# A change to a kernel

A Trainium2 kernel in Tile. Each change is traced through the code before it is run; then its result is given, and at the end why.

## The inputs

The reference program's inputs, by name, type and shape:

~~~text
L0_attn_x: float32 [2, 1024, 128]
L0_attn_ln_scale: float32 [128]
L0_attn_ln_bias: float32 [128]
L0_attn_wq: float32 [128, 128]
L0_attn_wk: float32 [128, 128]
L0_attn_wv: float32 [128, 128]
L0_ffn_gate_W: float32 [128, 8]
L0_ffn_W1: float32 [8, 128, 64]
L0_ffn_b1: float32 [8, 64]
L0_ffn_W2: float32 [8, 64, 128]
L0_ffn_b2: float32 [8, 128]
L0_ffn_Ws1: float32 [128, 64]
L0_ffn_bs1: float32 [64]
L0_ffn_Ws2: float32 [64, 128]
L0_ffn_bs2: float32 [128]
L0_ffn_route_scale: float32 []
L1_attn_Wq: float32 [128, 1024]
L1_attn_Wk: float32 [128, 512]
L1_attn_Wv: float32 [128, 512]
L1_attn_Wo: float32 [1024, 128]
L1_ffn_scale: float32 [128]
L1_ffn_gate_w: float32 [16, 128]
L1_ffn_gate_b: float32 [16]
L1_ffn_mlp1_w: float32 [16, 256, 128]
L1_ffn_mlp1_b: float32 [16, 256]
L1_ffn_mlp2_w: float32 [16, 128, 128]
L1_ffn_mlp2_b: float32 [16, 128]
~~~

## The kernel

This version passes the check below. Parts that the changes do not touch are left out, as marked.

~~~python
import math
from collections import Counter, defaultdict
from itertools import islice
from contextlib import ExitStack, contextmanager
import concourse.bass as bass
import concourse.tile as tile
from concourse import mybir
from concourse.masks import make_identity
F32 = mybir.dt.float32
F32R = mybir.dt.float32r
I32 = mybir.dt.int32
AF = mybir.ActivationFunctionType
ALU = mybir.AluOpType
AX = mybir.AxisListType
PE = mybir.EngineType.PE
PSUM = bass.MemoryType.PSUM
DRAM = bass.MemoryType.DRAM
D = 128
B = 2
T = 1024
NCHUNK = 4
CH = 512
TPC = 4
ORDER = """
# ... lines 25 to 28 left out
APART = (3, 7, 14, 15, 22, 23, 26, 27, 30, 31)
INV_SQRT_D = 1.0 / float(D) ** 0.5
def cols(t, w=128):
    return slice(t * w, (t + 1) * w)
def run(*gens):
    for g in gens:
        for _ in g:
            pass
class Side:
    def __init__(self, net=None):
        self.q = []
        self.net = net
    def add(self, gen):
        self.q.append(gen)
    def step(self, n=1):
        while n > 0 and self.q:
            with ExitStack() as ctx:
                if self.net is not None:
                    for ins in self.net.marks.values():
                        ctx.enter_context(self.net.tc.issue_after(ins.ins))
                if next(self.q[0], self) is self:
                    self.q.pop(0)
                else:
                    n -= 1
    def drain(self):
        while self.q:
            self.step()
class Net:
    def __init__(self, tc, aps):
        self.tc = tc
        self.nc = tc.nc
        self.a = aps
    def pool(self, ctx, name, bufs=1, space=None, side=None):
        kw = {} if space is None else {"space": space}
        if space is not DRAM:
            kw["reuse_waits"] = "tile"
        if side is not None:
            kw["side"] = side
        return ctx.enter_context(self.tc.tile_pool(name=name, bufs=bufs, **kw))
    def setup(self, ctx):
        nc = self.nc
        self.marks = {}
        self.fronts = set()
        self.nx = Counter()
        self.psu = None
        self.early = True
        self.const = self.pool(ctx, "const")
        self.small = self.pool(ctx, "small", 4)
        self.tok = self.pool(ctx, "tok", 2)
        self.hl = self.pool(ctx, "hl", 1)
        self.dram = self.pool(ctx, "dram", 2, DRAM)
        self.pst = self.pool(ctx, "pst", 3, PSUM)
        self.psy = self.pool(ctx, "psy", 1, PSUM)
        self.x = [self.const.tile([128, TPC, D], F32, name=f"x_{c}") for c in range(NCHUNK)]
        xin = self.a["x"].rearrange("(c t p) d -> c p t d", p=128, t=TPC)
        self.load_x = lambda c: nc.sync.dma_start(out=self.x[c], in_=xin[c])
        self.load_x(0)
        self.load_x(1)
        self.ident = self.const.tile([128, 128], F32, name="ident")
        make_identity(nc, self.ident)
        ones = self.tok.tile([128, CH], F32, tag="xT", name="ones")
        nc.vector.memset(ones, 1.0)
        self.zero = self.const.tile([128, 1], F32, name="zero")
        nc.vector.memset(self.zero, 0.0)
        self.ones_r = self.const.tile([128, 128], F32R, name="ones_r")
        nc.vector.tensor_copy(self.ones_r, ones[:, 0:128])
        self.ones = ones
    def pt(self, shape, name):
        return self.pst.tile(shape, F32, tag="t", name=name)
    def rsqrt(self, v, n, name):
        nc = self.nc
        y = self.small.tile([128, n], F32, tag="rsy", name=f"rs_{name}")
        w = self.small.tile([128, n], F32, tag="rsw", name=f"rw_{name}", bufs=1)
        nc.vector.tensor_single_scalar(w.bitcast(I32), v.bitcast(I32), 1, ALU.logical_shift_right)
        nc.vector.tensor_scalar(y.bitcast(I32), w.bitcast(I32), -1.0, float(0x5F3759DF), ALU.mult, ALU.add)
        for _ in range(3):
            nc.vector.tensor_mul(w, y, y)
            nc.vector.scalar_tensor_tensor(w, w, -0.5, v, ALU.mult, ALU.mult)
            nc.vector.scalar_tensor_tensor(y, w, 1.5, y, ALU.add, ALU.mult)
        return y
    def stats(self, srcs, name):
        nc = self.nc
        n = len(srcs)
        st = self.small.tile([128, n, nc.vector.BN_STATS_DIM], F32, tag="bnst", name=f"bs_{name}", bufs=1)
        mv = self.small.tile([128, n, 2], F32, tag="bnmv", name=f"mv_{name}", bufs=2)
        for i, src in enumerate(srcs):
            nc.vector.bn_stats(st[:, i, :], src)
            nc.vector.bn_aggr(mv[:, i, :], st[:, i, :])
            if i % 2 == 1:
                yield
        return mv
    def layer_norm(self, dsts, srcs, name, mul=1.0, eps=1e-5):
        nc = self.nc
        n = len(srcs)
        mv = yield from self.stats(srcs, name)
        v = self.small.tile([128, n], F32, tag="rsv", name=f"rv_{name}")
        nc.vector.tensor_scalar(v, mv[:, :, 1], mul, eps, ALU.mult, ALU.add)
        rs = self.rsqrt(v, n, name)
        yield
        for i in range(n):
            nc.vector.tensor_scalar(
                dsts[i], srcs[i], mv[:, i, 0:1], rs[:, i : i + 1], ALU.subtract, ALU.mult
            )
            if i % 2 == 1:
                yield
    def split(self, dst, src, lo=None):
        nc = self.nc
        k = nc.scalar.copy(dst[0], src)
        self.low_part = (lo or nc.vector).tensor_sub(dst[1], src, dst[0].bitcast(F32))
        return k
    def mm3(self, out, lhs, rhs, start=True, stop=True):
        for i, (l, r) in enumerate(((0, 0), (0, 1), (1, 0))):
            self.nc.tensor.matmul(out, lhsT=lhs[l], rhs=rhs[r], start=start and i == 0, stop=stop and i == 2)
    def transposes(self, dst, src):
        for t in range(TPC):
            self.nc.tensor.transpose(dst[:, cols(t)], src[:, t, :], self.ident)
    def attn0(self, ctx, cb, side_plan):
        nc, a = self.nc, self.a
        NG = 4
        wp = self.pool(ctx, "a0w")
        self.hot_r = wp.tile([128, CH], F32R, name="hot_r")
        nc.vector.tensor_copy(self.hot_r, self.ones)
        big = [self.pool(cb, "a0b0", side="right"), self.pool(ctx, "a0b1")]
        wk = self.pool(ctx, "a0wk", 2)
        ptp = self.pool(ctx, "a0pt", 8)
        ps_s = self.ps_s = self.pool(ctx, "a0s", 2, PSUM)
        def weight(name):
            return [wp.tile([128, 128], F32, name=name)] + [
                wp.tile([128, 128], F32R, name=f"{name}{i}") for i in range(2)
            ]
        wq, wk_, wq0, wk0 = (weight(x) for x in ("wq", "wk", "wq0s", "wk0s"))
        wv = wp.tile([128, 128], F32, name="wv")
        lnT = wp.tile([128, 2], F32, name="lnT")
        hm = wp.tile([128, 5], F32, name="hmask")
        mexp = [wp.tile([128, TPC, 128], F32R, name=f"mexp{i}") for i in range(2)]
        id_r = [wp.tile([128, 128], F32R, name=f"id_r{i}") for i in range(2)]
        lnsb = wp.tile([128, 2, D], F32, name="lnsb")
        ld = nc.sync.dma_start
        zero = self.zero
        ld(out=wq0[0], in_=a["a0wq0"])
        ld(out=wk0[0], in_=a["a0wk0"])
        ld(out=lnT, in_=a["a0lnT"])
        ld(out=hm, in_=a["hmask"])
        ld(out=wk_[0], in_=a["a0wk"])
        ld(out=wq[0], in_=a["a0wq"])
        ld(out=wv, in_=a["a0wv"])
        self.load_x(2)
        self.load_x(3)
        for w in (wq0, wk0):
            self.split(w[1:], w[0], nc.gpsimd)
        KS = [big[b].tile([128, NG, T], F32R, name=f"KS_{b}") for b in range(B)]
        V = [[big[b].tile([128, 4, 16, 32], F32, name=f"V_{b}_{i}") for i in range(2)] for b in range(B)]
        scratch = {}
        for k, c in [(0, 0), (1, 0), (1, 1), (0, 1), (1, 2), (1, 3), (0, 2), (0, 3)]:
            scratch[c, k] = self.dram.tile([NG, 4, 32, CH], F32, tag="a0d", name=f"{'qk'[k]}d_{c}", bufs=8)
        def ones_rows(cks):
            for c, k in cks:
                nc.sync.dma_start(out=scratch[c, k][:, :, 24:32, :], in_=self.hot_r.bitcast(F32))
            yield
        run(ones_rows(scratch))
# ... lines 189 to 192 left out
        def constants():
            with behind("lo"):
                for b in range(B):
                    for i in range(2):
                        nc.gpsimd.memset(V[b][i][:, :, :, 8:9], 1.0)
                nc.gpsimd.tensor_copy(id_r[0], self.ident)
                nc.gpsimd.tensor_scalar_mul(id_r[1], self.ident, hm[:, 4:5])
            for x in mexp:
                nc.scalar.copy(x.rearrange("p t r -> p (t r)"), zero.to_broadcast([128, CH]))
            yield
        xns, xTs = {}, {}
        after = {}
        def behind(name):
            return self.tc.issue_after(after[name].ins)
        def ln_stats(cs):
            n = TPC * len(cs)
            st = self.small.tile([128, n, nc.vector.BN_STATS_DIM], F32, tag="bnst", name=f"bs_a0_{cs[0]}", bufs=1)
            mv = self.small.tile([128, n, 2], F32, tag="bnmv", name=f"mv_a0_{cs[0]}", bufs=2)
            for i, c in enumerate(cs):
                for t in range(TPC):
                    k = i * TPC + t
                    nc.vector.bn_stats(st[:, k, :], self.x[c][:, t, :])
                    nc.vector.bn_aggr(mv[:, k, :], st[:, k, :])
                yield mv
        def ln_scale(cs, mv):
            n = TPC * len(cs)
            v = self.small.tile([128, n], F32, tag="rsv", name=f"rv_a0_{cs[0]}")
            nc.vector.tensor_scalar(v, mv[:, :, 1], 1.000001, 1e-11, ALU.mult, ALU.add)
            rs = self.rsqrt(v, n, f"a0_{cs[0]}")
            nm = self.small.tile([128, n], F32, tag="rsn", name=f"rn_a0_{cs[0]}", bufs=2)
            after["nm"] = nc.vector.scalar_tensor_tensor(nm, mv[:, :, 0], -1.0, rs, ALU.mult, ALU.mult)
            for i, c in enumerate(cs):
                lnp[c] = (mv, rs, nm, i * TPC)
        lnp = {}
        def prep_xn(c, act=range(TPC)):
            mv, rs, nm, k = lnp[c]
            xn = xns[c] = self.tok.tile([128, TPC, D], F32, tag="xn", name=f"xn0_{c}")
# ... lines 230 to 239 left out
        def prep_x0(c):
            tp = self.pt([128, CH], f"tp0_{c}")
            self.transposes(tp, xns[c])
            xT = self.tok.tile([128, CH], F32, tag="xT", name=f"xT0_{c}")
            xh = [self.hl.tile([128, CH], F32R, tag=f"fh{k}", name=f"xT{k}_{c}", bufs=3) for k in range(2)]
            self.marks["L"] = nc.scalar.activation(xh[0], tp, AF.Identity, bias=lnT[:, 1:2], scale=lnT[:, 0:1])
            nc.vector.tensor_scalar(xT, tp, lnT[:, 0:1], lnT[:, 1:2], ALU.mult, ALU.add)
            after["x"] = nc.vector.tensor_sub(xh[1], xT, xh[0].bitcast(F32))
            xTs[c] = (xT, xh)
            yield
        def prep_x(c, lo=None):
            tp = self.pt([128, CH], f"tp0_{c}")
            self.transposes(tp, xns[c])
            xT = self.tok.tile([128, CH], F32, tag="xT", name=f"xT0_{c}")
            self.marks["L"] = nc.scalar.activation(xT, tp, AF.Identity, bias=lnT[:, 1:2], scale=lnT[:, 0:1])
            yield
            xh = [self.hl.tile([128, CH], F32R, tag=f"fh{k}", name=f"xT{k}_{c}", bufs=3) for k in range(2)]
            self.marks["L"] = self.split(xh, xT, lo)
            after["lo"] = self.low_part
            xTs[c] = (xT, xh)
            yield
        def prep_q(c):
            p = self.pt([128, CH], f"pq_{c}")
            self.mm3(p, wq[1:], xTs[c][1])
            hl = [wk.tile([128, CH], F32R, tag=f"hl{k}", name=f"q{k}_{c}", bufs=4 - k) for k in range(2)]
            self.marks["L"] = self.split(hl, p)
            store(hl, (0, 0, 1), c, 0)
            if c == 0:
                loads.append((self.u0, lambda: qload(c)))
            yield
        def qload(c):
            if c > 0:
                QM[c] = wk.tile([128, NG, CH], F32R, tag="QM", name=f"QM_{c}")
            bands(QM[c], scratch[c, 0], 0 if c else 1)
        def banded(dst, w, c, k):
            p = self.pt([128, CH], f"pb{k}_{c}")
            for l, r in ((0, 0), (1, 0)):
                nc.tensor.matmul(p, lhsT=w[1 + l], rhs=xTs[c][1][r], start=l == 0, stop=False)
            return lambda: banded_low(p, dst, w, c, k)
        def banded_low(p, dst, w, c, k):
            nc.tensor.matmul(p, lhsT=w[1], rhs=xTs[c][1][1], start=False, stop=True)
            t = wk.tile([128, CH], F32R, tag="bt", name=f"bt{k}_{c}")
            self.marks["L"] = nc.scalar.activation(t, p, AF.Identity, bias=hm[:, 2 * k + 1 : 2 * k + 2], scale=hm[:, 2 * k : 2 * k + 1])
            after["b"] = nc.vector.tensor_sub(dst, p, t.bitcast(F32))
        def store(hl, order, c, k):
            d = scratch[c, k]
            for i, w in enumerate(order):
                self.marks["D"] = nc.sync.dma_start(out=d[:, :, 8 * i : 8 * i + 8, :], in_=hl[w].bitcast(F32))
            return d
        def bands(dst, d, g0):
            nc.sync.dma_start(out=dst[:, g0:].bitcast(F32), in_=d[g0:].rearrange("g j r t -> (j r) g t"))
        def prep_k(c):
            p = self.pt([128, CH], f"pk_{c}")
            self.mm3(p, wk_[1:], xTs[c][1])
            hl = [wk.tile([128, CH], F32R, tag=f"hl{k}", name=f"k{k}_{c}", bufs=4 - k) for k in range(2)]
            self.marks["L"] = self.split(hl, p)
            d = store(hl, (0, 1, 0), c, 1)
            (loads if c < 2 else late).append(
                (self.u0, lambda: bands(KS[c // 2][:, :, cols(c % 2, CH)], d, 1 if c < 2 else 0))
            )
            yield
        loads, late = [], []
        def prep_v(c):
            xT = xTs[c][0]
            p = self.pt([128, CH], f"pv_{c}")
            for t in range(TPC):
                nc.tensor.matmul(p[:, cols(t)], lhsT=xT[:, cols(t)], rhs=wv, start=True, stop=True)
            self.marks["L"] = nc.scalar.copy(
                V[c // 2][c % 2][:, :, :, 0:8], p.rearrange("p (t h d) -> p t h d", t=4, h=16)
            )
            yield
        def prep_res(c):
            xn = xns[c]
            with ExitStack() as ctx:
                ctx.enter_context(behind("lo"))
                nc.gpsimd.tensor_mul(xn, xn, lnsb[:, 0:1, :].to_broadcast([128, TPC, D]))
                nc.gpsimd.tensor_add(xn, xn, lnsb[:, 1:2, :].to_broadcast([128, TPC, D]))
                nc.gpsimd.tensor_add(self.x[c], self.x[c], xn)
            yield
        def prep_b(c, w, k, dst):
            banded(dst, w, c, k)()
            yield
        def weights0():
            with self.tc.issue_after(self.marks["D"].ins):
                self.ffn0_weights()
            yield
        QM = {}
        mxs = {}
        sts = []
        QX = {}
        def s_unit(n, t, h, pr):
            c, g = groups[n]
            if n not in mxs:
                mxs[n] = self.small.tile([128, 2, 4, TPC], F32, tag="mx", name=f"mx_{n}", bufs=3)
            ps = ps_s.tile([128, 2, CH], F32, tag="s", name=f"s_{n}_{t}_{h}_{pr}")
            for k in range(2):
                r = slice(32 * (2 * pr + k), 32 * (2 * pr + k) + 24)
                with ExitStack() as ctx:
                    if len(sts) > 5:
                        ctx.enter_context(self.tc.issue_after(sts[-5].ins))
                    self.last_s = nc.tensor.matmul(
                        ps[:, k, :], lhsT=QM[c][r, g, cols(t)], rhs=KS[c // 2][r, g, cols(h, CH)], start=True, stop=True
                    )
                if k == 0:
                    yield
            with behind("nm"):
                self.marks["V"] = nc.vector.tensor_reduce(
                    mxs[n][:, h, 2 * pr : 2 * pr + 2, t : t + 1], ps, AX.X, ALU.max, negate=True
                )
        def dense(ps, k):
            for _ in range(k):
                nc.tensor.matmul(ps, lhsT=self.ones_r, rhs=self.hot_r, start=True, stop=True)
        def s_finish(n):
            m = mxs.pop(n)
            x = mexp[n % 2]
            nc.vector.tensor_tensor(
                x.rearrange("p t (j r) -> p j t r", j=4)[:, :, :, 24], m[:, 0], m[:, 1], ALU.min
            )
            def row():
                c, g = groups[n]
                ps = self.pt([128, CH], f"qx_{n}")
                nc.tensor.matmul(ps, lhsT=id_r[1], rhs=QM[c][:, g, :], start=True, stop=False)
                for t in range(TPC):
                    nc.tensor.matmul(ps[:, cols(t)], lhsT=x[:, t, :], rhs=id_r[0], start=False, stop=t == 3)
                QX[n] = wk.tile([128, CH], F32R, tag="QX", name=f"QX_{n}", bufs=3)
                nc.scalar.copy(QX[n], ps)
            due[now[0] + 4].append(row)
        pairs = [None, None]
        sts.clear()
        def st_unit(n, kt, j, wide=False):
            c, g = groups[n]
            if j % 2 == 0:
                pairs[0] = ptp.tile([128, 2, CH], F32, tag="pt", name=f"pt_{n}_{kt}_{j}")
                pairs[1] = ps_s.tile([128, 2, CH], F32, tag="s", name=f"stw_{n}_{kt}_{j}") if wide else None
            e = pairs[0][:, j % 2, :]
            w = pairs[1]
            ps = self.pt([128, CH], f"st_{n}_{kt}_{j}") if w is None else w[:, j % 2, :]
            sts.append(
                nc.tensor.matmul(
                    ps, lhsT=KS[c // 2][32 * j : 32 * j + 25, g, cols(kt)], rhs=QX[n][32 * j : 32 * j + 25, :],
                    start=True, stop=True,
                )
            )
            if w is None:
                self.marks["A"] = nc.scalar.activation(e, ps, AF.Exp, scale=INV_SQRT_D)
            elif j % 2 == 1:
                self.marks["A"] = nc.scalar.activation(pairs[0], w, AF.Exp, scale=INV_SQRT_D)
            return e
        avs = {}
        def av_half(n, kt, i, es):
            c, g = groups[n]
            if (kt, i) == (0, 0):
                avs[n] = self.psy.tile([128, CH], F32, tag="y", name=f"av_{n}")
            q = cols(i, 256)
            def av(j):
                return nc.tensor.matmul(
                    avs[n][cols(j, 32), q], lhsT=V[c // 2][kt // 4][:, kt % 4, 4 * g + j, :], rhs=es[j][:, q],
                    start=kt == 0 and i == 0, stop=kt == 7 and i == 1, tile_position=(0, 32 * j),
                )
            if (kt, i) == (0, 0) and n % 4 == 0:
                dense(avs[n], BURST)
            first = av(3)
            with self.tc.issue_after(first.ins):
                for j in (2, 1, 0):
                    av(j)
        def av_finish(n):
            o = wk.tile([128, CH], F32, tag="avs", name=f"avs_{n}", bufs=1)
            nc.scalar.copy(o, avs.pop(n))
            due[now[0] + 5].append(lambda: av_add(n, o))
        def av_add(n, o):
            c, g = groups[n]
            tp = self.pt([128, CH], f"avt_{n}")
            for t in range(TPC):
                nc.tensor.transpose(tp[:, cols(t)], o[:, cols(t)], self.ident)
            tv = tp.rearrange("p (m e) -> p m e", e=32)
            rz = self.small.tile([128, 16], F32, tag="rz", name=f"rz_{n}")
            nc.vector.reciprocal(rz, tv[:, :, 8])
            ov = self.small.tile([128, 16, 8], F32, tag="ov", name=f"ov_{n}", bufs=1)
            nc.vector.tensor_mul(ov, tv[:, :, 0:8], rz.unsqueeze(2).to_broadcast([128, 16, 8]))
            self.nx[("a0", c)] += 1
            xs = self.x[c][:, :, cols(g, 32)]
            nc.gpsimd.tensor_add(xs, xs, ov.rearrange("p (t h) e -> p t (h e)", t=4))
        groups = [(c, g) for c in range(NCHUNK) for g in range(NG)]
        s_stream = [(n, t, h, pr) for n in range(16) for t in range(TPC) for h in range(2) for pr in range(2)]
        s_stream[:16] = [(0, t, h, pr) for h in range(2) for t in range(TPC) for pr in range(2)]
        t_stream = [(n, kt, j) for n in range(16) for kt in range(8) for j in range(4)]
        LEAD = 19
        BURST = 5
        AVLAG = 4
        hot = self.psy.tile([128, CH], F32, tag="y", name="hot")
        manual = self.tc.manual_schedule(engines={PE})
        manual.__enter__()
        dense(hot, 20)
        for mv in ln_stats((0,)):
            ln_scale((0,), mv)
# ... lines 435 to 442 left out
        with self.tc.issue_after(self.marks["L"].ins):
            for w in (wk_, wq):
                self.split(w[1:], w[0], nc.gpsimd)
        dense(hot, 4)
        QM[0] = wk.tile([128, NG, CH], F32R, tag="QM", name="QM_0")
        low = [
# ... lines 449 to 451 left out
        for f in low:
            f()
        dense(hot, 8)
        with behind("b"), self.tc.issue_after(self.marks["L"].ins):
            ln_scale((1, 2, 3), mv)
# ... lines 457 to 480 left out
        def warm(k):
            with self.tc.issue_after(self.last_s.ins):
                dense(hot, k)
        def s_gen():
            for n, t, h, pr in s_stream:
                yield from s_unit(n, t, h, pr)
                if (t, h, pr) == (3, 1, 1):
                    s_finish(n)
                yield
# ... lines 490 to 492 left out
        def tick():
            for f in due.pop(now[0], ()):
                f()
            now[0] += 1
        at = defaultdict(list)
# ... lines 498 to 500 left out
        with manual_end(manual):
            for u in range(2 * LEAD):
                next(sg)
                self.u0 = u
                if u % 2 == 1:
                    k, *gens = lead[u // 2]
                    for g in gens:
                        side.add(islice(g, 1))
                        side.drain()
                    warm(k)
                while loads and loads[0][0] + 3 <= u:
                    with self.tc.issue_after(self.marks["D"].ins):
                        loads.pop(0)[1]()
                tick()
            while loads:
                loads.pop(0)[1]()
            es = {}
            over = False
            plan = {24: weights0, **side_plan}
            u = 0
            while at or due:
                if u in (8, 136, 264):
                    qload(u // 128 + 1)
                if u in (40, 60):
                    late.pop(0)[1]()
                if u in plan:
                    side.add(plan[u]())
                if over:
                    if u % 2 == 0:
                        side.step(2 if u % 4 == 0 else 1)
                elif u % (4 if u < 160 else 10 if u < 300 else 6) == 2 and side.q:
                    side.step()
                if u == 160:
                    assert not side.q
                if u < 9 and u % 2 == 0:
                    warm(2)
                if u < len(t_stream):
                    es[t_stream[u]] = st_unit(*t_stream[u], over)
                over = next(sg, True) is True
                for n, kt, i in at.pop(u, ()):
                    av_half(n, kt, i, [es[n, kt, j] for j in range(4)])
                    if (kt, i) == (7, 1):
                        due[now[0] + 1].append(lambda n=n: av_finish(n))
                        if n == 7:
                            cb.close()
                tick()
                u += 1
            side.drain()
    def topk(self, sc, k, E, name):
        nc = self.nc
        n = sc.shape[1]
        idx = self.idx[:, 0:E].unsqueeze(1).to_broadcast([128, n, E])
        s1 = self.small.tile([128, n, 1], F32, tag="tk1", name=f"tk1_{name}")
        eq = self.small.tile([128, n, E], F32, tag="tk2", name=f"tk2_{name}", bufs=2)
        work = self.small.tile([128, n, E], F32, tag="tk3", name=f"tk3_{name}", bufs=2)
        sel = self.small.tile([128, n, E], F32, tag="tk4", name=f"tk4_{name}", bufs=2)
        first = self.small.tile([128, n, 1], F32, tag="tk5", name=f"tk5_{name}")
        for i in range(k):
            cur = sc if i == 0 else work
            m = first if i == 0 else s1
            nc.vector.tensor_reduce(m, cur, AX.X, ALU.max)
            nc.vector.tensor_tensor(eq, cur, m.to_broadcast([128, n, E]), ALU.is_equal)
            nc.vector.tensor_mul(eq, eq, idx)
            nc.vector.tensor_reduce(s1, eq, AX.X, ALU.max)
            nc.vector.tensor_tensor(eq, eq, s1.to_broadcast([128, n, E]), ALU.is_equal)
            if i + 1 < k:
                nc.vector.scalar_tensor_tensor(work, eq, -3.0e38, cur, ALU.mult, ALU.add)
            if i == 0:
                nc.vector.tensor_copy(sel, eq)
            else:
                nc.vector.tensor_add(sel, sel, eq)
            yield
        return sel, first
    def normalise(self, w, E, name):
        nc = self.nc
        n = w.shape[1]
        s = self.small.tile([128, n, 1], F32, tag="nrm", name=f"nrm_{name}")
        nc.vector.tensor_reduce(s, w[:, :, 0:E], AX.X, ALU.add)
        nc.vector.reciprocal(s, s)
        nc.vector.tensor_mul(w[:, :, 0:E], w[:, :, 0:E], s.to_broadcast([128, n, E]))
    def ffn0_weights(self):
        nc, a = self.nc, self.a
        wp = self.f0wp
        ld = nc.sync.dma_start
        self.f0gw = wp.tile([128, 8], F32, name="f0gw")
        self.f0w1 = [wp.tile([128, 576], F32, name="f0w1")] + [wp.tile([128, 576], F32R, name=f"f0w1{i}") for i in range(2)]
        self.f0b1 = wp.tile([128, 5], F32, name="f0b1")
        self.f0w2 = wp.tile([128, 5, 128], F32, name="f0w2")
        self.f0rs = wp.tile([128, 1], F32, name="f0rs")
        self.idx = self.const.tile([128, 16], F32, name="idx")
        ld(out=self.f0w1[0], in_=a["f0w1"])
        ld(out=self.f0gw, in_=a["f0gw"])
        ld(out=self.f0b1, in_=a["f0b1"])
        ld(out=self.f0w2, in_=a["f0w2"])
        ld(out=self.f0rs, in_=a["f0rs"].to_broadcast([128, 1]))
        ld(out=self.idx, in_=a["idx"].to_broadcast([128, 16]))
        self.split(self.f0w1[1:], self.f0w1[0], nc.gpsimd)
        self.f0st = {}
    def ffn0_front(self, *cs):
        nc = self.nc
        E = 8
        n = TPC * len(cs)
        name = f"f0_{cs[0]}"
        assert all(self.nx[("a0", c)] == 4 for c in cs)
        xls = [self.tok.tile([128, TPC, D], F32, tag="xn", name=f"f0xl_{c}") for c in cs]
        yield from self.layer_norm(
            [xl[:, t, :] for xl in xls for t in range(TPC)], [self.x[c][:, t, :] for c in cs for t in range(TPC)], name
        )
        def pt(shape, name):
            if self.psu is not None:
                return self.psu.tile(shape, F32, tag="v", name=name, bufs=1)
            return self.pt(shape, name)
        xTs, xhs = [], []
        for c, xl in zip(cs, xls):
            tp = pt([128, CH], f"f0tp_{c}")
            self.transposes(tp, xl)
            xT = self.tok.tile([128, CH], F32, tag="xT", name=f"f0T_{c}")
            nc.scalar.copy(xT, tp)
            xTs.append(xT)
            yield
        for c, xT in zip(cs, xTs):
            xh = [self.hl.tile([128, CH], F32R, tag=f"fh{k}", name=f"f0x{k}_{c}", bufs=3) for k in range(2)]
            self.split(xh, xT)
            xhs.append(xh)
            yield
        lg = pt([128, n, E], f"f0lg_{cs[0]}")
        for i, xT in enumerate(xTs):
            for t in range(TPC):
                nc.tensor.matmul(lg[:, TPC * i + t, :], lhsT=xT[:, cols(t)], rhs=self.f0gw, start=True, stop=True)
        sc = self.small.tile([128, n, E], F32, tag="f0sc", name=f"sc_{name}", bufs=2)
        nc.scalar.activation(sc, lg, AF.Exp, scale=-1.0)
        yield
        nc.vector.tensor_scalar(sc, sc, 1.0, None, ALU.add)
        nc.vector.reciprocal(sc, sc)
        nc.vector.tensor_scalar(sc, sc, self.f0rs, None, ALU.mult)
        yield
        sel, _ = yield from self.topk(sc, 2, E, name)
        g = self.small.tile([128, n, E + 1], F32, tag="f0g", name=f"g_{name}", bufs=2)
        nc.vector.memset(g[:, :, E : E + 1], 1.0)
        nc.vector.tensor_mul(g[:, :, 0:E], sc, sel)
        self.normalise(g, E, name)
        yield
        for i, c in enumerate(cs):
            gp = pt([E + 1, CH], f"f0gp_{c}")
            self.transposes(gp, g[:, TPC * i : TPC * i + TPC, :])
            gT = self.hl.tile([128, CH], F32, tag="fgT", name=f"f0gT_{c}", bufs=3)
            nc.scalar.copy(gT[64 : 65 + E], gp)
            gd = self.dram.tile([E, CH], F32, tag="f0gd", name=f"f0gd_{c}", bufs=4)
            nc.sync.dma_start(out=gd, in_=gT[64 : 64 + E])
            self.f0st[c] = (xhs[i], gT, gd)
            yield
    def ffn0_up(self, c):
        nc, wk = self.nc, self.f0k
        xh, gT, gd = self.f0st[c]
        gb = [wk.tile([128, CH], F32, tag="f0gb", name=f"f0gb_{c}_{f}", bufs=4) for f in range(4)]
        for e in range(8):
            nc.sync.dma_start(
                out=gb[e // 2][cols(e % 2, 64), :], in_=gd[e : e + 1, :].to_broadcast([64, CH])
            )
        hs = []
        for f in (4, 0, 1, 2, 3):
            m = 128 if f < 4 else 64
            if self.psu is None:
                p = self.pt([128, CH], f"f0p_{c}_{f}")
            else:
                p = self.psu.tile([128, CH], F32, tag="u", name=f"f0p_{c}_{f}", bufs=3)
            self.mm3(p[:m], [w[:, 128 * f : 128 * f + m] for w in self.f0w1[1:]], xh)
            h = gT if f == 4 else wk.tile([128, CH], F32, tag="f0h", name=f"f0h_{c}_{f}", bufs=6)
# ... lines 669 to 671 left out
            hs.append((h, m if f < 4 else 73, f))
            if self.early:
                yield
        self.f0st[c] = hs
        yield
    def ffn0_down(self, c):
        nc = self.nc
        hs = self.f0st.pop(c)
        whole = self.early
        if whole:
            y = self.psy.tile([128, TPC, D], F32, tag="y", name=f"f0y_{c}")
        for t in range(TPC):
            yt = y[:, t, :] if whole else self.pt([128, D], f"f0y_{c}_{t}")
            for h, m, f in hs:
                nc.tensor.matmul(yt, lhsT=h[:m, cols(t)], rhs=self.f0w2[:m, f, :], start=f == 4, stop=f == 3)
            if not whole:
                xt = self.x[c][:, t, :]
                nc.vector.tensor_add(xt, xt, yt)
# ... lines 690 to 695 left out
    def attn1_weights(self, ctx):
# ... lines 697 to 699 left out
        self.cos = wp.tile([128, T], F32, name="cos")
        self.sin = wp.tile([128, T], F32, name="sin")
        self.cmask = wp.tile([128, CH], F32, name="cmask")
        self.bmask = wp.tile([4, 4, 1], F32, name="bmask")
        self.a1wq = [wp.tile([128, 1024], F32R, name=f"a1wq{i}") for i in range(2)]
        self.a1wk = [wp.tile([128, 512], F32R, name=f"a1wk{i}") for i in range(2)]
        self.a1wvo = [wp.tile([128, 4, 256], F32R, name=f"a1wvo{i}") for i in range(2)]
        for ws, nm, i in ((self.a1wk, "a1wk", 0), (self.a1wq, "a1wq", 0), (self.a1wq, "a1wq", 1)):
            raw = self.tok.tile([128, CH], F32, tag="xT", name=f"r_{nm}{i}")
# ... lines 709 to 712 left out
        for kv in range(4):
            raw = self.tok.tile([128, CH], F32, tag="xT", name=f"r_wvo{kv}")
# ... lines 715 to 717 left out
            p = self.pt([128, 256], f"wvo_{kv}")
            nc.tensor.matmul(p, lhsT=raw[:, 0:128], rhs=raw[:, 128:384], start=True, stop=True)
            self.split([w[:, kv, :] for w in self.a1wvo], p)
            yield
# ... lines 722 to 726 left out
    def attn1_pools(self, ctx):
        self.a1x = self.pool(ctx, "a1x", 1, side="right")
        self.a1p = self.pool(ctx, "a1p", 2, side="right")
        self.a1r = self.pool(ctx, "a1r", 2, side="right")
        self.a1k = self.pool(ctx, "a1wkp", 2, side="right")
        rp = self.pool(ctx, "a1rows", side="right")
        self.rows = [rp.tile([128, 4, 128], F32R, name=f"rows_{i}") for i in range(3)]
        self.four_r = rp.tile([128, 128], F32R, name="four_r")
        for r in self.rows:
            self.nc.gpsimd.memset(r.bitcast(F32), 0.0)
        self.nc.gpsimd.memset(self.four_r.bitcast(F32), 0.0)
        self.nc.gpsimd.tensor_copy(self.four_r[0:4], self.ones_r[0:4].bitcast(F32))
    def attn1_x(self, b):
        return [self.a1x.tile([128, 2, CH], F32R, tag=f"a1xT{k}", name=f"a1xT{k}_{b}") for k in range(2)]
    def attn1_front(self, b, xh, i):
# ... lines 742 to 744 left out
        xl = self.tok.tile([128, TPC, D], F32, tag="xn", name=f"a1xl_{c}")
        yield from self.layer_norm(
            [xl[:, t, :] for t in range(TPC)], [self.x[c][:, t, :] for t in range(TPC)], f"a1_{c}"
        )
        tp = self.pt([128, CH], f"a1tp_{c}")
        self.transposes(tp, xl)
        self.split([w[:, i, :] for w in xh], tp)
        self.fronts.add((b, i))
        yield
    def rope(self, dst, p, i, name):
        nc, wk = self.nc, self.a1r
        cs = cols(i, CH)
        A = wk.tile([128, CH], F32, tag="rA", name=f"rA_{name}", bufs=2)
        Bt = wk.tile([128, CH], F32, tag="rB", name=f"rB_{name}")
        nc.vector.tensor_mul(A, p, self.cos[:, cs])
        nc.vector.tensor_mul(Bt[0:64], p[64:128], self.sin[64:128, cs])
        nc.vector.tensor_mul(Bt[64:128], p[0:64], self.sin[0:64, cs])
        nc.gpsimd.tensor_add(A, A, Bt)
        nc.scalar.copy(dst[0], A)
        nc.gpsimd.tensor_sub(dst[1], A, dst[0].bitcast(F32))
    def attn1_proj(self, b, kv, xh):
        nc, pp = self.nc, self.a1p
        K = [pp.tile([128, T], F32R, tag=f"K{k}", name=f"K{k}_{b}_{kv}") for k in range(2)]
        Q = [pp.tile([128, 2, T], F32R, tag=f"Q{k}", name=f"Q{k}_{b}_{kv}") for k in range(2)]
        V = pp.tile([128, 8, 2, 129], F32, tag="V", name=f"V_{b}_{kv}")
# ... lines 770 to 794 left out
    def rows_apart(self, b, kv, qc):
        return 16 * b + 4 * kv + qc in APART
    def attn1_s(self, kvt, b, kv, qc, res):
        nc, wk = self.nc, self.a1k
        K, Q, V = kvt
        m = self.small.tile([128, 4], F32, tag="a1m", name=f"m_{b}_{kv}_{qc}")
        for t in range(2):
            qt = 2 * qc + t
            n = (qt + 1) * 128
            for h in range(2):
                col = m[:, 2 * h + t : 2 * h + t + 1]
                ini = -3.0e38
                for k0 in range(0, n, CH):
                    k1 = min(n, k0 + CH)
                    s = self.a1s.tile([128, CH], F32, tag="s", name=f"s_{b}_{kv}_{h}_{qt}_{k0}")
                    with ExitStack() as ctx:
                        if len(self.sts1) > 4:
                            ctx.enter_context(self.tc.issue_after(self.sts1[-4].ins))
                        nc.tensor.matmul(
                            s[:, 0 : k1 - k0], lhsT=Q[0][:, h, cols(qt)], rhs=K[0][:, k0:k1], start=True, stop=True
                        )
                    if k1 < n:
                        ini = self.small.tile([128, 1], F32, tag="pm", name=f"pm_{b}_{kv}_{h}_{qt}_{k0}")
# ... lines 818 to 823 left out
                    yield
        tp = self.pt([4, 128], f"mt_{b}_{kv}_{qc}")
        nc.tensor.transpose(tp, m, self.ident)
        if self.rows_apart(b, kv, qc):
            mb = wk.tile([128, 4, 128], F32, tag="mb", name=f"mb_{b}_{kv}_{qc}")
            nc.scalar.copy(mb[0:4, 0, :], tp)
            md = self.dram.tile([4, 128], F32, tag="a1md", name=f"md_{b}_{kv}_{qc}", bufs=4)
            nc.sync.dma_start(out=md, in_=mb[0:4, 0, :])
# ... lines 832 to 834 left out
            return
        r = self.rows[self.nx["rows"] % len(self.rows)]
        self.nx["rows"] += 1
        nc.vector.tensor_mul(r[0:4], self.bmask.to_broadcast([4, 4, 128]), tp.unsqueeze(1).to_broadcast([4, 4, 128]))
        res[(b, kv, qc)] = r
        yield
    def attn1_st(self, kvt, b, kv, qc, kt, mr):
        nc, wk = self.nc, self.a1k
        K, Q, V = kvt
        last = kt == 2 * qc + 1
        w = 128 if last else 256
        q0 = 2 * qc * 128 + 256 - w
        p = self.pt([128, 2, 256], f"st_{b}_{kv}_{qc}_{kt}")
        o = p[:, :, 256 - w :]
        apart = self.rows_apart(b, kv, qc)
        for i, (l, r) in enumerate(((0, 0), (0, 1), (1, 0))):
            k = nc.tensor.matmul(
                o, lhsT=K[l][:, cols(kt)], rhs=Q[r][:, :, q0 : q0 + w], start=i == 0, stop=apart and i == 2
            )
        self.sts1.append(k)
        self.marks["E"] = k
        mv = mr.rearrange("p (h t) q -> p h (t q)", h=2)[:, :, 256 - w :]
        if not apart:
            nc.tensor.matmul(o, lhsT=self.four_r, rhs=mv, start=False, stop=True)
        e = wk.tile([128, 2, 256], F32, tag="pt", name=f"pt_{b}_{kv}_{qc}_{kt}", bufs=4)
        if apart:
# ... lines 861 to 863 left out
        self.marks["A"] = k
        if kt >= 2 * qc:
            d = e[:, :, cols(kt - 2 * qc)]
            nc.gpsimd.affine_select(d, d, [[0, 2], [1, 128]], ALU.is_ge, 0.0, base=0, channel_multiplier=-1)
        return e
    def attn1_av(self, kvt, b, kv, qc, kt, e, acc):
        nc = self.nc
        V = kvt[2]
        for t in range(2):
            qt = 2 * qc + t
            if kt > qt:
                continue
            if kt == 0:
                if t == 0:
                    o = self.a1o.tile([128, CH], F32, tag="o", name=f"o_{b}_{kv}_{qt}")
                else:
                    o = self.psy.tile([128, CH], F32, tag="y", name=f"o_{b}_{kv}_{qt}")
                acc[t] = o[:, 0:258].rearrange("p (h d) -> p h d", h=2)
            for h in range(2):
                nc.tensor.matmul(
                    acc[t][:, h, :], lhsT=e[:, h, cols(t)], rhs=V[:, kt, h, :],
                    start=(kt == 0 and h == 0), stop=(kt == qt and h == 1),
                )
            if kt == qt:
                self.nx[("a1", 2 * b + qt // 4)] += 1
                rz = self.small.tile([128, 2, 1], F32, tag="a1rz", name=f"rz_{b}_{kv}_{qt}")
                nc.vector.reciprocal(rz, acc[t][:, :, 128:129])
                xt = self.x[2 * b + qt // 4][:, qt % 4, :]
                w = self.a1k.tile([128, 2, 128], F32, tag="fin", name=f"w_{b}_{kv}_{qt}", bufs=1)
# ... lines 893 to 896 left out
    def attn1(self, first, first_gen, xh, side_plan):
# ... lines 898 to 918 left out
        def s_stream():
            for b, kv, qc in units:
                need = 5 if qc < 2 else 10
                while pdone.get((b, kv), 0) < need:
                    next(ps)
                yield from self.attn1_s(kvts[(b, kv)], b, kv, qc, mres)
        ps = proj_stream()
        next(ps)
        ss = s_stream()
        lead = 0
        lag = []
        step = 0
        for u, (b, kv, qc) in enumerate(units):
            for g in side_plan.get(u, ()):
                extra.add(g())
            kvt = kvts[(b, kv)]
            while (b, kv, qc) not in mres:
                next(ss)
                lead += 1
            mr = mres.pop((b, kv, qc))
            acc = {}
            for kt in range(2 * qc + 2):
                e = self.attn1_st(kvt, b, kv, qc, kt, mr)
                step += 1
                while lead < 13 + step * 28 // 20:
# ... lines 944 to 947 left out
                while sum(pdone.values()) - 5 < want:
                    if next(ps, 1) == 1:
                        break
                extra.step()
                lag.append((kvt, b, kv, qc, kt, e, acc))
                if len(lag) > 1:
                    self.attn1_av(*lag.pop(0))
        for args in lag:
            self.attn1_av(*args)
        extra.drain()
    def ffn1_weights(self):
        nc, a = self.nc, self.a
        wp = self.f1wp
        E = 16
        ld = nc.sync.dma_start
        self.f1w1 = [wp.tile([128, E, 128], F32R, name=f"f1w1{i}") for i in range(2)]
        self.f1w2 = [wp.tile([128, E, 128], F32R, name=f"f1w2{i}") for i in range(2)]
        self.f1gw = wp.tile([128, E], F32, name="f1gw")
        self.f1gb = wp.tile([128, E], F32, name="f1gb")
        self.f1b1 = wp.tile([128, E], F32, name="f1b1")
        self.f1b2 = wp.tile([E, 128], F32, name="f1b2")
        self.f1sc = wp.tile([128, 1], F32, name="f1sc")
# ... lines 970 to 974 left out
        for nm, ws in (("f1w1", self.f1w1), ("f1w2", self.f1w2)):
            for q in range(4):
                raw = self.tok.tile([128, CH], F32, tag="xT", name=f"{nm}r{q}").rearrange("p (e i) -> p e i", e=4)
# ... lines 978 to 987 left out
    def ffn1_front(self, c):
        nc = self.nc
        E = 16
# ... lines 991 to 993 left out
        v = self.small.tile([128, 2 * TPC], F32, tag="f1v", name=f"f1v_{c}")
# ... lines 995 to 998 left out
        xl = self.tok.tile([128, TPC, D], F32, tag="xl", name=f"f1xl_{c}")
        tt = self.tok.tile([128, TPC, D], F32, tag="xn", name=f"f1tt_{c}")
# ... lines 1001 to 1006 left out
        nc.gpsimd.tensor_add(x, x, xl)
        tp = self.pt([128, CH], f"f1tp_{c}")
        self.transposes(tp, tt)
        xT = self.tok.tile([128, CH], F32, tag="xT", name=f"f1T_{c}")
        nc.scalar.mul(xT, tp, self.f1sc)
        yield
        xh = [self.hl.tile([128, CH], F32R, tag=f"fh{k}", name=f"f1x{k}_{c}", bufs=3) for k in range(2)]
# ... lines 1014 to 1016 left out
        for t in range(TPC):
            nc.tensor.matmul(lg[:, t, :], lhsT=xT[:, cols(t)], rhs=self.f1gw, start=True, stop=True)
        g = self.small.tile([128, TPC, E], F32, tag="f1g", name=f"f1g_{c}", bufs=2)
        nc.vector.tensor_add(g, lg, self.f1gb.unsqueeze(1).to_broadcast([128, TPC, E]))
# ... lines 1021 to 1026 left out
        for _ in range(6 if c < 2 else 1):
# ... lines 1028 to 1033 left out
        gT = self.hl.tile([E, CH], F32, tag="fgT", name=f"f1gT_{c}", bufs=3)
        nc.scalar.copy(gT, gp)
        gd = self.dram.tile([E, CH], F32, tag="f1gd", name=f"f1gd_{c}", bufs=4)
# ... lines 1037 to 1039 left out
    def ffn1_back(self, c, wk, pu, out):
        nc = self.nc
        E = 16
        LAG = 7
# ... lines 1044 to 1046 left out
        def bcast(e):
            gb = wk.tile([128, CH], F32, tag="f1gb", name=f"f1gb_{c}_{e}", bufs=8)
            nc.sync.dma_start(out=gb, in_=gd[e : e + 1, :].to_broadcast([128, CH]))
            gbs.append(gb)
        for e in range(4):
            bcast(e)
        y = self.psy.tile([128, CH], F32, tag="y", name=f"f1y_{c}")
        nc.tensor.matmul(y, lhsT=self.f1b2, rhs=gT, start=True, stop=False)
        hs = []
        for e in range(E + LAG):
            if e + 4 < E:
                bcast(e + 4)
            if e < E:
                p = pu.tile([128, CH], F32, tag="u", name=f"f1p_{c}_{e}")
                self.mm3(p, [w[:, e, :] for w in self.f1w1], xh)
                f = wk.tile([128, CH], F32, tag="f", name=f"f1f_{c}_{e}", bufs=5)
# ... lines 1063 to 1066 left out
            if 0 <= d < E:
                fs = [wk.tile([128, CH], F32R, tag=f"fs{k}", name=f"f1s{k}_{c}_{d}", bufs=8) for k in range(2)]
                self.split(fs, hs[d], nc.gpsimd if d % 5 in (1, 3) and d < (E if c < 3 else 10) else nc.vector)
                hs[d] = fs
            d = e - LAG
# ... lines 1072 to 1074 left out
        yT = wk.tile([128, CH], F32, tag="f1yT", name=f"f1yT_{c}")
        nc.scalar.copy(yT, y)
        yield
        tp = self.pt([128, TPC, D], f"f1ytp_{c}")
        for t in range(TPC):
            nc.tensor.transpose(tp[:, t, :], yT[:, cols(t)], self.ident)
        res = self.tok.tile([128, TPC, D], F32, tag="xl", name=f"res_{c}")
        nc.vector.tensor_add(res, self.x[c], tp)
        nc.sync.dma_start(out=out[c], in_=res)
        yield
@contextmanager
def manual_end(manual):
    try:
        yield
    finally:
        manual.__exit__(None, None, None)
def interleave(main, *sides, ratio=1):
    s = Side()
    for g in sides:
        s.add(g)
    for _ in main:
        s.step(ratio)
    s.drain()
def held(net, gen):
    while True:
        with ExitStack() as ctx:
            for ins in net.marks.values():
                ctx.enter_context(net.tc.issue_after(ins.ins))
            if next(gen, gen) is gen:
                return
        yield
def later(gen, n):
    for _ in range(n):
        yield
    yield from gen
def build(tc, aps, upto=4):
    n = Net(tc, aps)
    out = aps["out"].rearrange("(c t p) d -> c p t d", p=128, t=TPC)
    def dump():
        for c in range(NCHUNK):
            tc.nc.sync.dma_start(out=out[c], in_=n.x[c])
    with ExitStack() as ctx:
# ... lines 1117 to 1141 left out
        with ExitStack() as c0:
# ... lines 1143 to 1149 left out
            n.psu = None
            n.early = False
        with ExitStack() as c2:
            with ExitStack() as c3:
                n.a1s = n.pool(c3, "a1s", 3, PSUM)
                n.a1o = n.pool(c3, "a1o", 1, PSUM)
                def front1():
                    xh[1] = n.attn1_x(1)
                    yield from n.attn1_front(1, xh[1], 0)
                    yield from n.attn1_front(1, xh[1], 1)
                def weights1():
                    cr.close()
                    n.f1wp = n.pool(c2, "f1w")
                    yield from n.ffn1_weights()
# ... lines 1164 to 1225 left out
def kernel(**inputs):
# ... lines 1227 to 1232 left out
    for k, v in arrays.items():
        aps[k] = nc.dram_tensor(f"in_{k}", v.shape, mybir.dt.from_np(v.dtype), kind="ExternalInput").ap()
    aps["out"] = nc.dram_tensor("out_0", (B * T, D), F32, kind="ExternalOutput").ap()
    with tile.TileContext(nc, schedule_with_timeline_sim=True) as tc:
        build(tc, aps)
    r = run_bass_kernel_spmd(nc, [{f"in_{k}": v for k, v in arrays.items()}], core_ids=[0])
    return np.asarray(r.results[0]["out_0"]).reshape(B, T, D)
~~~

## The check

Each version is built for the chip and then run in the instruction-level simulator with its race detector on. The run must end, and the outputs must be finite and agree with the reference within bounds. A version can fail by a data race, a semaphore race, a deadlock, NaN or inf, wrong values, a read of memory that it has not written, or a refusal by the build. The simulator fills memory that was never written with NaN and refuses most reads of bytes that still belong to an earlier tile. Tile gives a tile its slot at its first write; tiles of one tag take their slots in the order in which the code first writes them, while other ready work may be reordered; a deadlock over slots is found when the kernel is built.

## Change 1, to the kernel above

~~~diff
--- before.py
+++ after.py
@@ -72,6 +72,7 @@
         self.nx = Counter()
         self.psu = None
         self.early = True
+        self.owed = 0
         self.const = self.pool(ctx, "const")
         self.small = self.pool(ctx, "small", 4)
         self.tok = self.pool(ctx, "tok", 2)
@@ -142,8 +143,12 @@
     def transposes(self, dst, src):
         for t in range(TPC):
             self.nc.tensor.transpose(dst[:, cols(t)], src[:, t, :], self.ident)
+    def dense(self, ps, k):
+        for _ in range(k):
+            self.nc.tensor.matmul(ps, lhsT=self.ones_r, rhs=self.hot_r, start=True, stop=True)
     def attn0(self, ctx, cb, side_plan):
         nc, a = self.nc, self.a
+        dense = self.dense
         NG = 4
         wp = self.pool(ctx, "a0w")
         self.hot_r = wp.tile([128, CH], F32R, name="hot_r")
@@ -346,9 +351,6 @@
                 self.marks["V"] = nc.vector.tensor_reduce(
                     mxs[n][:, h, 2 * pr : 2 * pr + 2, t : t + 1], ps, AX.X, ALU.max, negate=True
                 )
-        def dense(ps, k):
-            for _ in range(k):
-                nc.tensor.matmul(ps, lhsT=self.ones_r, rhs=self.hot_r, start=True, stop=True)
         def s_finish(n):
             m = mxs.pop(n)
             x = mexp[n % 2]
@@ -371,6 +373,9 @@
             if j % 2 == 0:
                 pairs[0] = ptp.tile([128, 2, CH], F32, tag="pt", name=f"pt_{n}_{kt}_{j}")
                 pairs[1] = ps_s.tile([128, 2, CH], F32, tag="s", name=f"stw_{n}_{kt}_{j}") if wide else None
+                if wide and self.owed:
+                    dense(pairs[1][:, 0, :], self.owed)
+                    self.owed = 0
             e = pairs[0][:, j % 2, :]
             w = pairs[1]
             ps = self.pt([128, CH], f"st_{n}_{kt}_{j}") if w is None else w[:, j % 2, :]
@@ -388,7 +393,7 @@
         avs = {}
         def av_half(n, kt, i, es):
             c, g = groups[n]
-            if (kt, i) == (0, 0):
+            if n not in avs:
                 avs[n] = self.psy.tile([128, CH], F32, tag="y", name=f"av_{n}")
             q = cols(i, 256)
             def av(j):
@@ -396,7 +401,7 @@
                     avs[n][cols(j, 32), q], lhsT=V[c // 2][kt // 4][:, kt % 4, 4 * g + j, :], rhs=es[j][:, q],
                     start=kt == 0 and i == 0, stop=kt == 7 and i == 1, tile_position=(0, 32 * j),
                 )
-            if (kt, i) == (0, 0) and n % 4 == 0:
+            if (kt, i) == (0, 0) and n % 8 == 0:
                 dense(avs[n], BURST)
             first = av(3)
             with self.tc.issue_after(first.ins):
@@ -537,6 +542,9 @@
                 if u < len(t_stream):
                     es[t_stream[u]] = st_unit(*t_stream[u], over)
                 over = next(sg, True) is True
+                if u % 32 == 7 and 7 < u < len(t_stream):
+                    avs[u // 32] = self.psy.tile([128, CH], F32, tag="y", name=f"av_{u // 32}")
+                    dense(avs[u // 32], 1)
                 for n, kt, i in at.pop(u, ()):
                     av_half(n, kt, i, [es[n, kt, j] for j in range(4)])
                     if (kt, i) == (7, 1):
@@ -613,6 +621,8 @@
         xTs, xhs = [], []
         for c, xl in zip(cs, xls):
             tp = pt([128, CH], f"f0tp_{c}")
+            if self.early and c in (0, 2):
+                self.dense(tp, 4)
             self.transposes(tp, xl)
             xT = self.tok.tile([128, CH], F32, tag="xT", name=f"f0T_{c}")
             nc.scalar.copy(xT, tp)
@@ -627,6 +637,7 @@
         for i, xT in enumerate(xTs):
             for t in range(TPC):
                 nc.tensor.matmul(lg[:, TPC * i + t, :], lhsT=xT[:, cols(t)], rhs=self.f0gw, start=True, stop=True)
+        self.owed = 2
         sc = self.small.tile([128, n, E], F32, tag="f0sc", name=f"sc_{name}", bufs=2)
         nc.scalar.activation(sc, lg, AF.Exp, scale=-1.0)
         yield
~~~

### Trace

1. Hunks in order.
- `setup`: `self.owed = 0`, a Python counter.
- `dense` becomes a method with the same body. It reads `ones_r` (const) and `hot_r` (pool `a0w`) and writes a PSUM tile. `attn0` aliases it, and the local def is removed.
- `st_unit`: when `wide and self.owed`, `dense` writes `pairs[1][:, 0, :]`, one bank of the two-bank `ps_s` tile, tag `s`.
- `av_half`: the tile is made when `n not in avs`, and the burst occurs at `n % 8 == 0`.
- Tick loop: at `u % 32 == 7`, 7 < u < 512, a tile of tag `y` (pool `psy`, one slot) is made and one dense matmul is written into it.
- `ffn0_front`: four dense matmuls into `tp` for c 0 or 2 while `early`; `self.owed = 2` after the logits.

2. The `dense` method. `self.ones_r` is written in `setup` by `nc.vector.tensor_copy(self.ones_r, ones[:, 0:128])`. `self.hot_r` is written by the `tensor_copy` that follows its allocation in `attn0`. The alias `dense = self.dense` is bound at the top of `attn0`, ahead of every call such as `dense(hot, 20)` and the one inside `warm`. The operands are F32R [128,128] and F32R [128,512] with an fp32 output of 512 columns, exactly one bank. The names and shapes close.

3. Does the early dense matmul damage the accumulation in `avs[n]`? Take n = 1 at u = 39. One matmul with `start=True` writes 128 partitions by 512 columns and leaves all bits of the bank set. `av(3)` then runs with `start=kt == 0 and i == 0` on partitions 96-127, columns 0-255. As the Trainium skill's PSUM page states, `first_mm` clears the bits of the whole 2 KiB bank for the quadrants written, so columns 256-511 are clear there too. The half with i=1 has `start=False`, finds clear bits and overwrites the dense values. Calls for j = 2, 1, 0 do the same in the other three quadrants. At kt=1 the bits are set and both halves add. Nothing of the dense product survives.

4. Do the dictionary keys agree? The first trip is u = 39 with key 1; a middle trip is u = 263 with key 8; the last is u = 487 with key 15, since 519 exceeds 511. Key 0 is left to `av_half`. For n = 8 the tile holds one dense matmul, then the burst of five, then the real groups. `av_finish` pops the key once. With `n not in avs` a later kt finds the tile. Were `av_half(n, 0, 0)` to run before tick 32n+7, the new line would replace a live tile. The new line stands before the `at.pop` loop, so an equal tick is safe, and `st_unit` for j=3 of kt=0 is at tick 32n+3.

5. Does the one slot of tag `y` come free in time? The new tile's first write moves to tick 32n+7. PE order is fixed by `manual_schedule(engines={PE})`, so all matmuls of group n-1 and its `av_finish` copy must be traced before it. The last kt of group n-1 has its j=3 at u = 32n-1. `AVLAG = 4` added to that gives 32n+3 for i=0. If i=1 comes within two ticks, it is at most 32n+5, and `due[now[0] + 1]` puts the copy in tick 32n+6, ahead of tick 32n+7. With that schedule the dense matmul waits only on an earlier copy on ScalarE, and no cycle arises. The filling of `at` is among the left-out lines, so the exact offset is not shown. A half as late as 32n+6 would put the copy after the dense matmul and make a slot cycle. The printed constant fits tick 7 as j=3 plus `AVLAG`; the suspicion is not confirmed.

6. Can another user of tag `y` fall between tick 7 and `av_half`? `hot` is written before the loop. `ffn0_down` uses `psy` when `early`, but any such use during a group would already conflict with `avs` live across nearly all ticks. The gap opened by step 5 is at most a few ticks. Calls of `ffn0_down` come from lines left out, and nothing printed places one there.

7. The owed matmuls. `over` becomes true when `s_gen` ends: 256 units at two steps each are 512, less the 38 lead steps, hence u near 474. The first wide `st_unit` after a front has passed its logits, at even j, makes the tile and issues two dense matmuls on its bank 0. Then the j-even score matmul writes the same [128,512] bank with `start=True`, clearing the bits in all four quadrants. The second bank is written at odd j, and only then is `pairs[0]` read from `w`. PE writes land in issue order, per the Trainium skill, so the Exp sees only scores. Tile order in tag `s` is unchanged, since the dense write follows the same `tile()` call. If `owed` is left nonzero after the last wide unit, nothing else reads it.

8. The dense matmuls in `tp`. They write the full bank; the four `transposes` then overwrite columns 0-511 in full, and `nc.scalar.copy(xT, tp)` reads after that. Stale products cannot remain: the four fp32 transposes of [128,128] cover every column and partition. Transposes go through `nc.tensor.transpose` into the same 128 columns each, and nothing in the group accumulates.

9. Is `hot_r` still live at each such call? It lives in pool `a0w` on `attn0`'s `ctx`, as does `ps_s`. The `psu` tags `u` and `v` take 3 + 1 banks; with `pst` 3, `psy` 1 and `ps_s` 4 that is 12, above 8, so `ps_s` and with it `a0w` must be closed once `psu` exists. A front with `early` true and c = 2 under `psu` would read a tile whose pool has closed. Which chunks run there is in left-out `build`. Chunk 2 finishes its group 11 near u = 400, so its front can run inside `attn0`, and the heavier `side.step(2 if u % 4 == 0 else 1)` after u = 474 suits it. Chunk 3 cannot finish before the end and is excluded by `c in (0, 2)`. `fh` and `fgT` with `bufs=3` match three chunks held from `attn0`. The reading is consistent with `hot_r` live, yet not proved.

10. Ordering of side work. `Side.step` wraps the generator in `issue_after` of the marks; the added matmuls sit beside the transposes on PE and gain only same-engine edges to earlier instructions. No backward edge appears.

11. Weighing. Values are protected everywhere by a later start over the same bank. Two risks rest on unseen lines: a slot cycle on tag `y` if the last half is later than 32n+5, and a read of `hot_r` after `a0w` closes if chunk 2's front runs under `psu`. Neither follows from printed code. The riskiest new access is the early write to `avs[n]`, closed for data by `start=kt == 0 and i == 0` and, on the likely offset, for the slot by `due[now[0] + 1]`. The forecast is that it passes, with moderate confidence.

Verdict before the run: it passes the check (chance of passing: 66 in 100).

### Result

The version passed the check. It also gave the right result on a Trainium2 chip.

## Why change 1 passed

A near version deadlocked:

~~~text
DeadlockException: Deadlock detected!
Tile QM_2_1749 (needed by I-1750, InstDMACopy from kernel.py::295) is waiting for a slot of tag 'QM' of pool 'a0wk' (bufs=2); all of that tag's slots are held by QM_0_275, QM_1_676.
Tile r_a1wq1_3200 (needed by I-3201, InstDMACopy from kernel.py::718) is waiting for a slot of tag 'xT' of pool 'tok' (bufs=2); all of that tag's slots are held by r_a1wk0_2898, r_a1wq0_3066.
Tile av_0_674 (needed by I-675, InstMatmult from kernel.py::148) is waiting for a slot of tag 'y' of pool 'psy' (bufs=1); all of that tag's slots are held by hot_175.
If the tiles on a line above must be live at the same time, raise bufs= for their tag or give some of them another tag.
[cut]
~~~

From that version to this one:

~~~diff
--- before.py
+++ after.py
@@ -394,4 +394,6 @@
         def av_half(n, kt, i, es):
             c, g = groups[n]
+            if n not in avs:
+                avs[n] = self.psy.tile([128, CH], F32, tag="y", name=f"av_{n}")
             q = cols(i, 256)
             def av(j):
@@ -541,5 +543,5 @@
                     es[t_stream[u]] = st_unit(*t_stream[u], over)
                 over = next(sg, True) is True
-                if u % 32 == 7 and u < len(t_stream):
+                if u % 32 == 7 and 7 < u < len(t_stream):
                     avs[u // 32] = self.psy.tile([128, CH], F32, tag="y", name=f"av_{u // 32}")
                     dense(avs[u // 32], 1)
~~~

The fragile place is tag `y` of `psy`, with one slot, when `hot` hands over to `av_0`. `hot` is still written inside the tick loop: `if u < 9 and u % 2 == 0: warm(2)` runs at u = 0, 2, 4, 6 and 8. `manual_schedule(engines={PE})` keeps PE in traced order, so a write to `av_0` traced before the burst at u = 8 waits for a slot that `hot` cannot give up until after it.

The near version tested `u % 32 == 7 and u < len(t_stream)`, so at u = 7 it made `av_0` and issued a dense matmul. The message shows this: `av_0_674`, needed by I-675, waits for the slot held by `hot_175`. Its `QM` and `xT` lines are likely work stuck behind that wait.

Here `7 < u` skips group 0, and `if n not in avs` lets `av_half` make that tile. Within a tick, `warm(2)` stands before `at.pop`, so a first half at u = 8 or later is safe. The `at` lines are left out; the pass supports that timing.

The products added to `avs[n]` do no harm to values: `start=kt == 0 and i == 0` clears the bank's bits in each quadrant written, by the PSUM page's rule, so both halves of kt=0 overwrite them. The rule that decides comes from the code and the message.

The trace in hindsight. Step 6 is false: "`hot` is written before the loop"; `warm(2)` writes it at u = 0, 2, 4, 6 and 8. The trace therefore missed the handover the near version broke, though step 4 noted that key 0 is left to `av_half`.

Step 5's "would put the copy after the dense matmul and make a slot cycle" is unsupported: only PE is manually ordered, and the copy is on ScalarE (not run). Its fit of tick 7 would also put group 0's first half at u = 7, ahead of the `hot` write at u = 8, the order that deadlocked.

Step 3 decided the values in `avs[n]`, and steps 7 and 8 those in the other two places. Steps 5, 6 and 9 rested on left-out lines; the pass settles slot order and `hot_r` for this version.

To carry over. When the first write of a one-slot tag is moved earlier under a manual PE order, list every later write to the previous holder, warm-up matmuls inside the loop included, and check the first trip separately.
